# A change to a kernel

A Trainium2 kernel in Tile for eight cores. Each change is traced through the code before it is run; then its result is given, and at the end why.

## The inputs

From the reference program:

~~~python
kernel_name = 'mk_early_fusion_d1_tok_img768_r4_aaea8b'
~~~

The reference program's inputs, by name, type and shape, before any split over the cores:

~~~text
x: bfloat16 [8, 3, 96, 96]
txt: bfloat16 [8, 128, 192]
L0_tok_proj_w: bfloat16 [192, 768]
L0_tok_proj_b: bfloat16 [192]
L0_tok_pos_embed: bfloat16 [1, 36, 192]
L0_attn_e: bfloat16 [2, 512, 192]
L0_attn_p: bfloat16 [2, 512, 192]
L0_attn_ln_w: bfloat16 [192]
L0_attn_W_qk: bfloat16 [12, 192]
L0_attn_W_o: bfloat16 [192, 2304]
L0_attn_wte: bfloat16 [50257, 192]
L0_ffn_ln_w: bfloat16 [192]
L0_ffn_w_router: bfloat16 [192, 16]
L0_ffn_wi: bfloat16 [16, 192, 768]
L0_ffn_wo: bfloat16 [16, 768, 192]
~~~

## The kernel

This version passes the check below.

~~~python
import math
import concourse.bass as bass
from concourse import mybir
C8 = ("core_a", "core_b", "hbm")
BF = mybir.dt.bfloat16
F16 = mybir.dt.float16
F32 = mybir.dt.float32
ALU = mybir.AluOpType
ACTF = mybir.ActivationFunctionType
AX = mybir.AxisListType.X
E = 192
H = 12
NEXP = 16
V = 50257
NW = 9408
G8 = [list(range(8))]
EPS1, EPS2 = 1e-5, 1e-6
def input_shard_spec():
    return {
        "x": (C8, None, None, None),
        "txt": (C8, None, None),
        "L0_attn_W_o": (None, C8),
        "L0_attn_wte": (None, C8),
        "L0_ffn_wi": (C8, None, None),
        "L0_ffn_wo": (C8, None, None),
    }
def kernel(tc, ins, outs):
    nc = tc.nc
    out = outs[0]
    V_, A_, P_, T_, S_ = nc.vector, nc.scalar, nc.gpsimd, nc.tensor, nc.sync
    with tc.sbuf_pool(name="sb", bufs=1) as sb, tc.psum_pool(name="pw_", bufs=3) as pw_, tc.psum_pool(name="ps_", bufs=3) as ps_, tc.psum_pool(name="pa_", bufs=2) as pa_:
        ms = tc.manual_schedule()
        ms.__enter__()
        def st(shape, dt, name):
            return sb.tile(shape, dt, name=name)
        def ps(shape, dt, name, tag="w"):
            return {"w": pw_, "s": ps_, "a": pa_}[tag].tile(shape, dt, name=name, tag=tag)
        wsrc = st([128, 480], BF, "wsrc")
        def warm(n, tag="s"):
            junk = ps([128, 480], F32, "junk", tag)
            for i in range(n):
                T_.matmul(junk[:], ones[:], wsrc[:], start=True, stop=True)
        xs = st([48, 6, 96], BF, "xs")
        H_b = st([128, E], BF, "hb")
        rows = st([13, E], BF, "rows")
        rows_f = st([1, E], BF, "rows_f")
        pw = st([96, 2, 768], BF, "pw")
        wo_n = st([96, 2, 288], BF, "wo_n")
        pos = st([36, E], BF, "pos")
        pb = st([1, E], BF, "pb")
        rt = st([96, 2, NEXP], BF, "rt")
        lnf_row = st([128, E], BF, "lnf_row")
        def xload(q, c):
            q.dma_start(out=xs[16 * c : 16 * c + 16], in_=ins["x"][0, c].rearrange("(h q) w -> q h w", q=16))
        wte = ins["L0_attn_wte"][:].rearrange("r c -> (r c)")
        wt = st([128, NW], BF, "wt")
        wtv = wte[0 : 128 * NW].rearrange("(p f) -> p f", p=128)
        NWC = [0, 2400, 4800, 7200, NW]
        def wload(i):
            return S_.dma_start(out=wt[:, NWC[i] : NWC[i + 1]], in_=wtv[:, NWC[i] : NWC[i + 1]])
        xload(S_, 0)
        xload(A_, 1)
        xload(S_, 2)
        P_.dma_start(out=rows[0:12, :], in_=ins["L0_attn_W_qk"][:, :])
        A_.dma_start(out=pw[:], in_=ins["L0_tok_proj_w"][:].rearrange("(j p) d -> p j d", p=96))
        S_.dma_start(out=H_b[:], in_=ins["txt"][0])
        A_.preload_act_table_set("natural_log_exp_and_others")
        P_.dma_start(out=rows[12:13, :], in_=ins["L0_attn_ln_w"][:].unsqueeze(0))
        S_.dma_start(out=wo_n[:], in_=ins["L0_attn_W_o"][:].rearrange("(j p) d -> p j d", p=96))
        S_.dma_start(out=pos[:], in_=ins["L0_tok_pos_embed"][0])
        S_.dma_start(out=pb[:], in_=ins["L0_tok_proj_b"][:].unsqueeze(0))
        wload(0)
        wload(1)
        ones = st([128, 128], BF, "ones")
        V_.memset(ones[:], 1.0)
        V_.memset(wsrc[:], 0.0)
        warm(7)
        ident = st([128, 128], BF, "ident")
        P_.affine_select(ident[:], ones[:], pattern=[[-1, 128]], compare_op=ALU.is_equal, fill=0.0, base=0, channel_multiplier=1)
        epsc = st([128, 3], F32, "epsc")
        for i, v in enumerate((1e-10 / (1 + EPS1), 1e-5, 1e-11 / (1 + EPS2))):
            V_.memset(epsc[:, i : i + 1], v)
        zeros = st([128, 128], BF, "zeros")
        V_.memset(zeros[:], 0.0)
        mask = st([128, 128], BF, "mask")
        P_.affine_select(mask[:], zeros[:], pattern=[[-1, 128]], compare_op=ALU.is_ge, fill=-1e30, base=0, channel_multiplier=1)
        nreg = st([128, 2], F32, "nreg")
        P_.iota(nreg[:], pattern=[[36, 2]], base=1, channel_multiplier=1, allow_small_or_imprecise_dtypes=True)
        V_.reciprocal(nreg[:], nreg[:])
        vA = st([96, 2, 128], BF, "vA")
        P_.memset(vA[:], 0.0)
        PB = st([128, 6, 384], BF, "PB")
        P_.memset(PB[:, :, 164:220], 0.0)
        PAn = st([36, 6, 128], BF, "PAn")
        P_.memset(PAn[:], 0.0)
        for c in (164, 219):
            P_.memset(PB[:, :, c : c + 1], 1.0)
        for c in (36, 91):
            P_.memset(PAn[:, :, c : c + 1], 1.0)
        P_.dma_start(out=rows_f[:], in_=ins["L0_ffn_ln_w"][:].unsqueeze(0))
        P_.dma_start(out=rt[:], in_=ins["L0_ffn_w_router"][:].rearrange("(k p) e -> p k e", p=96))
        P_.dma_start(out=lnf_row[:], in_=ins["L0_ffn_ln_w"][:].partition_broadcast(128))
        cols = st([96, 2, 13], F32, "cols")
        w2 = st([96, 2, H], F32, "w2")
        lnAs = st([96, 2], F32, "lnAs")
        def small_rows(part):
            if part == 0:
                rps = small_rows.t = ps([96, 2, 14], BF, "rps")
                for k in range(2):
                    T_.transpose(rps[:, k, 0:13], rows[:, k * 96 : k * 96 + 96], ident[0:13, 0:13])
                return
            V_.tensor_copy(cols[:], small_rows.t[:, :, 0:13])
            V_.tensor_mul(w2[:], cols[:, :, 0:H], cols[:, :, 12:13].to_broadcast([96, 2, H]))
            A_.activation(w2[:], w2[:], ACTF.Square, scale=float((1.0 / math.sqrt(E)) ** 0.5 * (1 + EPS1) ** -0.5))
            V_.tensor_scalar(lnAs[:], cols[:, :, 12], float((1 + EPS1) ** -0.5), None, ALU.mult)
        xhT = st([96, 2, 164], BF, "xhT")
        vT = st([96, 2, 128], BF, "vT")
        qw = st([96, 2, H, 164], BF, "qw")
        def stats(src, n, dst, name):
            s6 = st([128, 6], F32, "s6" + name)
            V_.bn_stats(s6[0:n], src)
            V_.bn_aggr(dst, s6[0:n])
        ln = {}
        def ln_stats(c, n, src):
            mv = st([128, 2], F32, f"mv{c}")
            stats(src, n, mv[0:n], f"a{c}")
            rs = st([128, 1], F32, f"rs{c}")
            A_.activation(rs[0:n], mv[0:n, 1:2], ACTF.Ln, bias=epsc[0:n, 0:1])
            A_.activation(rs[0:n], rs[0:n], ACTF.Exp, scale=-0.5)
            ln[c] = (mv, rs)
        def ln_norm(c, n, src):
            mv, rs = ln[c]
            xh = ln[c] = st([128, E], BF, f"xh{c}")
            V_.tensor_scalar(xh[0:n], src, mv[0:n, 0:1], rs[0:n], ALU.subtract, ALU.mult)
        def ln_trans(c, n):
            xh = ln[c]
            xtp = ps([96, 2, 128], BF, "xtp")
            for k in range(2):
                T_.transpose(xtp[:, k, 0:n], xh[0:n, k * 96 : k * 96 + 96], ident[0:n, 0:n])
            ln[c] = xtp
        def ln_evac(c, n):
            lo, hi = (36, 164) if c else (0, 36)
            V_.tensor_copy(xhT[:, :, lo:hi], ln[c][:, :, 0:n])
        def make_vT(c, n):
            for k in range(2):
                A_.mul(vT[:, k, :] if c else vA[:, k, 0:36], ln[c][:, k, 0:n], lnAs[:, k : k + 1])
            if c == 0:
                P_.tensor_copy(vA[:, :, 92:128], vA[:, :, 0:36])
        def make_qw(lo, hi, hs, eng=V_):
            nh = hs.stop - hs.start
            eng.tensor_tensor(
                qw[:, :, hs, lo:hi],
                xhT[:, :, lo:hi].unsqueeze(2).to_broadcast([96, 2, nh, hi - lo]),
                w2[:, :, hs].unsqueeze(3).to_broadcast([96, 2, nh, hi - lo]),
                ALU.mult,
            )
        fsel = st([128, 3, 24, 6], BF, "fsel")
        P_.memset(fsel[:], 1.0)
        P_.affine_select(fsel[:], fsel[:], pattern=[[8, 3], [-1, 24], [-24, 6]], compare_op=ALU.is_equal, fill=0.0, base=0, channel_multiplier=1)
        nego = st([128, 128], BF, "nego")
        P_.memset(nego[:], -(2.0**-16))
        xp = st([48, 576], BF, "xp")
        xpv = xp[:].rearrange("p (w h v) -> p w h v", w=16, h=6)
        V_.tensor_copy(xpv[:], xs[:].rearrange("p h (v w) -> p w h v", w=16))
        small_rows(0)
        xT = st([96, 2, 4, 36], BF, "xT")
        for hf in range(2):
            xps = ps([96, 4, 3, 12], F32, "xps")
            for th in range(3):
                T_.matmul(xps[:, :, th, :].rearrange("p f c -> p c f"), xp[:, th * 192 + hf * 96 : th * 192 + hf * 96 + 96], ident[0:48, 0:48], start=True, stop=True)
            (V_.tensor_copy if hf else A_.copy)(
                xT[:, hf].rearrange("p d (c r) -> p d c r", r=3),
                xps[:].rearrange("p f t c -> p (f t) c").rearrange("p (r d) c -> p d c r", d=4),
            )
        projT = st([96, 8, E], BF, "projT")
        pjs = []
        def projtrans(g):
            pt = ps([96, 4, E], BF, "pt", "s")
            for c in range(4):
                for j in range(2):
                    T_.transpose(pt[:, c, j * 96 : j * 96 + 96], pw[:, j, (4 * g + c) * 96 : (4 * g + c + 1) * 96], ident[0:96, 0:96])
            pjs.append(pt)
        warm(2)
        projtrans(0)
        ln_stats(1, 128, H_b[:])
        small_rows(1)
        A_.copy(projT[:, 0:4, :], pjs[0][:])
        projtrans(1)
        warm(2)
        ln_norm(1, 128, H_b[:])
        ln_trans(1, 128)
        V_.tensor_copy(projT[:, 4:8, :], pjs[1][:])
        wop = ps([96, 3, E], BF, "wop")
        for m in range(3):
            for j in range(2):
                T_.transpose(wop[:, m, j * 96 : j * 96 + 96], wo_n[:, j, m * 96 : m * 96 + 96], ident[0:96, 0:96])
        hA = ps([36, E], F32, "hA", "a")
        for db in range(4):
            for hf in range(2):
                T_.matmul(hA[:], xT[:, hf, db, :], projT[:, db * 2 + hf, :], start=(db == 0 and hf == 0), stop=False)
        T_.matmul(hA[:], ident[0:36, 0:36], pos[:], start=False, stop=False)
        T_.matmul(hA[:], ones[0:1, 0:36], pb[:], start=False, stop=True)
        wol = st([96, 3 * E], BF, "wol")
        A_.copy(wol[:], wop[:].rearrange("p m d -> p (m d)"))
        ln_evac(1, 128)
        make_qw(36, 164, slice(0, 3))
        A_.copy(wt[0:1, NWC[2] : NWC[2] + 1], wol[0:1, 0:1])
        ln_stats(0, 36, hA[:])
        make_vT(1, 128)
        woT = st([96, 8, 3 * E], BF, "woT")
        with tc.collective(replica_groups=G8, shared_outs=[woT[:]], sems=1) as cc:
            (recv,) = cc.sems
            inc = cc.remote_dma_broadcast_einops(woT[:], wol[:], remote_sem=recv, repeat="R p f -> S p R f")
            cc.wait_inc(recv, inc, acquire=[woT[:]])
        for i in range(2, 4):
            wload(i)
        wt2 = st([81, 24], BF, "wt2")
        S_.dma_start(out=wt2[:], in_=wte[128 * NW : V * 24].rearrange("(p f) -> p f", p=81))
        wi = st([96, 2, 2, 768], BF, "wi")
        S_.dma_start(out=wi[:], in_=ins["L0_ffn_wi"][:].rearrange("e (k p) f -> p e k f", p=96))
        wo = st([128, 2, 6, E], BF, "wo")
        S_.dma_start(out=wo[:], in_=ins["L0_ffn_wo"][:].rearrange("e (p f) d -> p e f d", p=128))
        woh = woT[:].rearrange("p r f -> p (r f)").rearrange("p (h k d) -> p h k d", h=H, k=2)
        for g in range(1, 4):
            make_qw(36, 164, slice(3 * g, 3 * g + 3), P_)
        ln_norm(0, 36, hA[:])
        Hh = st([128, E], F32, "Hh")
        A_.copy(Hh[0:36, :], hA[:])
        nm = st([128, H], F32, "nm")
        lB = st([128, H], F32, "lB")
        rB = st([128, H], F32, "rB")
        sBs = {}
        def seg(h):
            return PB[:, h // 2, 220:384] if h % 2 else PB[:, h // 2, 0:164]
        def parts(g):
            for i0, n in ((0, 2), (1, 1)):
                odd = (3 * g + i0) % 2
                yield slice(i0, i0 + 2 * n - 1, 2), slice(3 * g + i0, 3 * g + i0 + 2 * n - 1, 2), (36 if odd else 0), (0 if odd else 128), n
        def scoresB(g):
            sB = sBs[g] = ps([128, 3, 164], F32, "sB", "s")
            for si, sh, tx, im, n in parts(g):
                o = sB[:, si, tx : tx + 128]
                T_.matmul(o, ident[:], mask[:].unsqueeze(1).to_broadcast([128, n, 128]), start=True, stop=False)
                for k in range(2):
                    T_.matmul(o, xhT[:, k, 36:164], qw[:, k, sh, 36:164], start=False, stop=(k == 1))
        def scoresBA(g):
            for si, sh, tx, im, n in parts(g):
                for k in range(2):
                    T_.matmul(sBs[g][:, si, im : im + 36], xhT[:, k, 36:164], qw[:, k, sh, 0:36], start=(k == 0), stop=(k == 1))
        def maxB(g):
            hs = slice(3 * g, 3 * g + 3)
            V_.tensor_reduce(nm[:, hs], sBs[g][:], axis=AX, op=ALU.max, negate=True)
        def expB(g):
            for i in range(3):
                h = 3 * g + i
                A_.activation(seg(h), sBs[g][:, i, :], ACTF.Exp, bias=nm[:, h : h + 1], accum_out=lB[:, h : h + 1])
        def normB(g):
            hs = slice(3 * g, 3 * g + 3)
            V_.reciprocal(rB[:, hs], lB[:, hs])
            for i in range(3):
                h = 3 * g + i
                (P_ if i == 2 and g < 3 else V_).tensor_scalar(seg(h), seg(h), rB[:, h : h + 1], None, ALU.mult)
        PA = st([36, 6, 2, 36], BF, "PA")
        mA = st([36, H], F32, "mA")
        tA = st([36, H, 36], F32, "tA")
        lA = st([36, 6, 2], F32, "lA")
        sA_ = []
        def scoresA():
            sA = ps([36, H, 36], F32, "sA")
            sA_.append(sA)
            T_.matmul(sA[:], ident[0:36, 0:36], mask[0:36, 0:36].unsqueeze(1).to_broadcast([36, H, 36]), start=True, stop=False)
            for k in range(2):
                T_.matmul(sA[:], xhT[:, k, 0:36], qw[:, k, :, 0:36], start=False, stop=(k == 1))
        def softA0():
            V_.tensor_reduce(mA[:], sA_[0][:], axis=AX, op=ALU.max)
            V_.tensor_tensor(tA[:], sA_[0][:], mA[:].unsqueeze(2).to_broadcast([36, H, 36]), ALU.subtract)
            A_.activation(PA[:].rearrange("p a b c -> p (a b) c"), tA[:], ACTF.Exp)
        def softA1():
            V_.tensor_reduce(lA[:], PA[:], axis=AX, op=ALU.add)
            V_.reciprocal(lA[:], lA[:])
            for j in range(2):
                P_.tensor_tensor(PAn[:, :, 92 * j : 92 * j + 36], PA[:, :, j, :], lA[:, :, j : j + 1].to_broadcast([36, 6, 36]), ALU.mult)
        UA = st([128, 6, E], BF, "UA")
        UB = st([128, H, E], BF, "UB")
        ups = {}
        def makeUB(g):
            up = ups[g] = ps([128, 2, E], F32, "up")
            for k in range(2):
                T_.matmul(up[:], vT[:, k, :], woh[:, 2 * g : 2 * g + 2, k, :], start=(k == 0), stop=(k == 1))
        def evUB(g, act):
            (A_.copy if act else V_.tensor_copy)(UB[:, 2 * g : 2 * g + 2, :], ups[g][:])
        def makeUA(g):
            up = ps([128, 2, E], F32, "upA")
            for j in range(2):
                for k in range(2):
                    T_.matmul(up[64 * j : 64 * j + 64], vA[:, k, 64 * j : 64 * j + 64], woh[:, 4 * g + j : 4 * g + j + 3 : 2, k, :], start=(k == 0), stop=(k == 1))
            (V_.tensor_copy if g == 1 else A_.copy)(UA[:, 2 * g : 2 * g + 2, :], up[:])
        wsum = ps([128, 24 * 20], F32, "wsum", "a")
        wsi = [0]
        def wte_row(n):
            for i in range(wsi[0], wsi[0] + n):
                T_.matmul(wsum[0:1], nego[:, 0:1], wt[:, 480 * i : 480 * i + 480], start=(i == 0), stop=False)
            wsi[0] += n
        wacc = ps([128, 3], F32, "wacc", "a")
        NCH = 36
        def wte_sum(i0, i1):
            for i in range(i0, i1):
                a = 4800 + i * 128
                T_.matmul(wacc[:, i % 3 : i % 3 + 1], wt[:, a : a + 128], ones[:, 0:1], start=(i == 0), stop=(i == NCH - 1))
        PTA = st([128, 6, 164], BF, "PTA")
        PTB = st([128, H, 128], BF, "PTB")
        def transB(g, act):
            pt = ps([128, 3, 128], BF, "ptb", "s")
            for i in range(3):
                h = 3 * g + i
                T_.transpose(pt[:, i, :], seg(h)[:, 36:164] if h % 2 else seg(h)[:, 0:128], ident[:])
            (A_.copy if act else V_.tensor_copy)(PTB[:, 3 * g : 3 * g + 3, :], pt[:])
        def transBA(p0, p1, act):
            pt = ps([128, 3, 128], BF, "ptba", "s")
            for p in range(p0, p1):
                T_.transpose(pt[:, p - p0, :], PB[:, p, 128:256], ident[:])
            (A_.copy if act else V_.tensor_copy)(PTA[:, p0:p1, 36:164], pt[:, 0 : p1 - p0, :])
        def transA(act):
            pt = ps([128, 6, 36], BF, "pta", "s")
            for p in range(6):
                T_.transpose(pt[:, p, :], PAn[:, p, :], ident[0:36, 0:36])
            (A_.copy if act else V_.tensor_copy)(PTA[:, :, 0:36], pt[:])
        aB = ps([128, E], F32, "aB", "a")
        acc = {1: aB}
        def attend(g):
            for h in range(3 * g, 3 * g + 3):
                T_.matmul(aB[:], PTB[:, h, :], UB[:, h, :], start=(h == 0), stop=False)
        def attendA(c):
            lo, hi = (36, 164) if c else (0, 36)
            if c == 0:
                acc[0] = ps([36, E], F32, "aA", "a")
            for p in range(6):
                T_.matmul(acc[c][:], PTA[:, p, lo:hi], UA[:, p, :], start=(c == 0 and p == 0), stop=(p == 5))
        wte_row(2)
        scoresB(0)
        ln_trans(0, 36)
        ln_evac(0, 36)
        make_vT(0, 36)
        wte_row(2)
        make_qw(0, 36, slice(0, 3))
        scoresBA(0)
        scoresB(1)
        maxB(0)
        lfp = ps([96, 2], F32, "lfp")
        for k in range(2):
            T_.matmul(lfp[:, k : k + 1], rows_f[:, k * 96 : k * 96 + 96], ones[0:1, 0:1], start=True, stop=True)
        lnF_ = st([96, 2], F32, "lnF")
        A_.copy(lnF_[:], lfp[:])
        rts = st([96, 2, NEXP], BF, "rts")
        for k in range(2):
            A_.mul(rts[:, k, :], rt[:, k, :], lnF_[:, k : k + 1])
        lnFs = st([96, 2], F32, "lnFs")
        A_.mul(lnFs[:], lnF_[:], float((1 + EPS2) ** -0.5))
        make_qw(0, 36, slice(3, 6))
        wte_row(1)
        scoresBA(1)
        expB(0)
        make_qw(0, 36, slice(6, 12))
        maxB(1)
        expB(1)
        wte_row(1)
        scoresB(2)
        scoresBA(2)
        maxB(2)
        expB(2)
        scoresA()
        softA0()
        wte_row(1)
        scoresB(3)
        scoresBA(3)
        wte_row(1)
        iota = st([128, 512], F16, "iota")
        P_.iota(iota[:], pattern=[[1, 512]], base=0, channel_multiplier=0, allow_small_or_imprecise_dtypes=True)
        tab = st([1, 8, 2], F16, "tab")
        P_.iota(tab[:], pattern=[[32, 8], [256, 2]], base=-1, channel_multiplier=0, allow_small_or_imprecise_dtypes=True)
        thr = st([128, 2, 2, 8, 2], F32, "thr")
        P_.iota(thr[:], pattern=[[32, 2], [0, 2], [32, 8], [256, 2]], base=32, channel_multiplier=0, allow_small_or_imprecise_dtypes=True)
        thr = thr[:].rearrange("p i c a b -> p i c (a b)")
        onesh = st([1, 128], F16, "onesh")
        P_.memset(onesh[:], 1.0)
        identh = st([128, 128], F16, "identh")
        P_.tensor_copy(identh[:], ident[:])
        jrow = st([1, 128], F16, "jrow")
        P_.iota(jrow[:].rearrange("o (a b) -> o a b", a=8), pattern=[[32, 8], [1, 16]], base=0, channel_multiplier=0, allow_small_or_imprecise_dtypes=True)
        iR = st([128, 4], F32, "iR")
        P_.iota(iR[:].rearrange("p (a b) -> p a b", a=2), pattern=[[256, 2], [16, 2]], base=0, channel_multiplier=0, allow_small_or_imprecise_dtypes=True)
        normB(0)
        maxB(3)
        expB(3)
        makeUB(0)
        makeUB(1)
        wte_row(1)
        makeUB(2)
        normB(1)
        transB(0, False)
        transBA(0, 1, False)
        wte_row(1)
        wte_sum(0, NCH)
        evUB(0, False)
        evUB(1, True)
        evUB(2, True)
        normB(2)
        transB(1, False)
        transBA(1, 3, False)
        wsm = st([128, 3], BF, "wsm")
        V_.tensor_scalar(wsm[:], wacc[:], -(2.0**-16), None, ALU.mult)
        wsv = wsum[0:1].rearrange("o (r c) -> o c r", c=24)
        for j in range(3):
            T_.matmul(wsv[:, :, 0:6], wsm[:, j : j + 1], fsel[:, j], start=False, stop=False)
        T_.matmul(wsv[:, :, 0], nego[0:81, 0:1], wt2[:], start=False, stop=True)
        avb = st([1, 24], BF, "avb")
        with nc.allow_low_precision("rounded once, as the gathered mean is"):
            V_.tensor_reduce(avb[:], wsv, axis=AX, op=ALU.add)
        avg = st([1, 8, 24], BF, "avg")
        with tc.collective(replica_groups=G8, shared_outs=[avg[:]], sems=1) as cc:
            (recv,) = cc.sems
            inc = cc.remote_dma_broadcast_einops(avg[:], avb[:], remote_sem=recv, repeat="R p f -> S p R f")
            cc.wait_inc(recv, inc, acquire=[avg[:]])
        makeUB(3)
        evUB(3, True)
        attend(0)
        normB(3)
        makeUB(4)
        evUB(4, True)
        transB(2, False)
        transBA(3, 4, True)
        attend(1)
        makeUB(5)
        evUB(5, True)
        transB(3, False)
        softA1()
        transBA(4, 6, True)
        attend(2)
        attend(3)
        tri = st([128, 128], BF, "tri")
        P_.affine_select(tri[:], ones[:], pattern=[[1, 128]], compare_op=ALU.is_ge, fill=0.0, base=0, channel_multiplier=-1)
        sel = st([128, 2, 2, 82], BF, "sel")
        P_.memset(sel[:], 1.0)
        for c, off in ((0, 0), (1, 36)):
            P_.affine_select(sel[:, c], sel[:, c], pattern=[[-1, 2], [-2, 82]], compare_op=ALU.is_equal, fill=0.0, base=off, channel_multiplier=1)
        mv = st([128, 2, 2], F32, "mvb")
        P_.memset(mv[:], 1.0)
        hc = st([128, 2, E], BF, "hc")
        P_.memset(hc[:, 0, :], 0.0)
        P_.tensor_scalar(lnf_row[:], lnf_row[:], float((1 + EPS2) ** -0.5), None, ALU.mult)
        avp = ps([96, 2], F32, "avp")
        for k in range(2):
            T_.matmul(avp[:, k : k + 1], avg[0:1].rearrange("p r f -> p (r f)")[:, k * 96 : k * 96 + 96], ones[0:1, 0:1], start=True, stop=True)
        V_.tensor_scalar(vA[:, :, 36], avp[:], 65536.0 / V, None, ALU.mult)
        V_.tensor_copy(vA[:, :, 91], vA[:, :, 36])
        transA(False)
        makeUA(0)
        makeUA(1)
        makeUA(2)
        attendA(0)
        attendA(1)
        h2 = st([128, 2, E], F32, "h2")
        warm(6)
        cs = ((0, 36, Hh[0:36, :]), (1, 128, H_b[:]))
        s6 = st([128, 2, 6], F32, "s6")
        for c, n, src in cs:
            V_.scalar_tensor_tensor(h2[0:n, c, :], acc[c][:], nreg[0:n, c : c + 1], src, ALU.mult, ALU.add)
            V_.bn_stats(s6[0:n, c, :], h2[0:n, c, :])
        for c, n, _ in cs:
            V_.bn_aggr(mv[0:n, c, :], s6[0:n, c, :])
        for c, n, _ in cs:
            V_.tensor_scalar(hc[0:n, c, :], h2[0:n, c, :], mv[0:n, c, 0:1], None, ALU.subtract)
        rr = st([128, 2, 2], F32, "rr")
        nzT = st([96, 2, 256], BF, "nzT")
        for k in range(2):
            nzp = ps([96, 256], BF, "nzp")
            for c in (1, 0):
                T_.transpose(nzp[:, c * 128 : c * 128 + 128], hc[:, c, k * 96 : k * 96 + 96], ident[:])
            (V_.tensor_copy, A_.copy)[k](nzT[:, k, :], nzp[:])
        warm(1)
        for i in range(2):
            A_.activation(rr[:, i, :], mv[:, :, 1], ACTF.Ln, bias=epsc[:, i + 1 : i + 2])
        A_.activation(rr[:], rr[:], ACTF.Exp, scale=-0.5)
        lg = ps([128, 2, NEXP], F32, "lg")
        for c in range(2):
            for k in range(2):
                T_.matmul(lg[:, c, :], nzT[:, k, c * 128 : c * 128 + 128], rts[:, k, :], start=(k == 0), stop=(k == 1))
        warm(1)
        mx = st([128, 2], F32, "mx")
        V_.tensor_reduce(mx[:], lg[:], axis=AX, op=ALU.max)
        mxb = mx[:].unsqueeze(2).to_broadcast([128, 2, NEXP])
        oh = st([128, 2, NEXP], BF, "oh")
        V_.tensor_tensor(oh[:], lg[:], mxb, ALU.is_equal)
        ls = st([128, 2, NEXP], F32, "ls")
        V_.tensor_tensor(ls[:], lg[:], mxb, ALU.subtract)
        p = st([128, 2], F32, "p")
        for c in range(2):
            A_.activation(ls[:, c, :], ls[:, c, :], ACTF.Exp, scale=rr[:, 1, c : c + 1], accum_out=p[:, c : c + 1])
        prp = ps([128, 2, NEXP], F32, "prp")
        tabr = tab[:].rearrange("o a b -> o (a b)")
        T_.matmul(prp[:], onesh[:], tabr.unsqueeze(1).to_broadcast([1, 2, NEXP]), start=True, stop=False)
        T_.matmul(prp[:, 0, :], tri[0:36, :], oh[0:36, 0, :], start=False, stop=False)
        T_.matmul(prp[:, 1, :], ones[0:36, :], oh[0:36, 0, :], start=False, stop=False)
        T_.matmul(prp[:, 1, :], tri[:], oh[:, 1, :], start=False, stop=True)
        warm(6)
        g_ = st([128, 2, NEXP], F32, "g_")
        V_.tensor_tensor(g_[:], prp[:], thr[:, 0], ALU.is_ge)
        V_.scalar_tensor_tensor(g_[:], g_[:], 4096.0, prp[:], ALU.mult, ALU.add)
        V_.reciprocal(p[:], p[:])
        V_.tensor_tensor(g_[:], g_[:], oh[:], ALU.mult)
        sc = st([128, 2], F32, "sc")
        V_.tensor_mul(sc[:], p[:], rr[:, 1, :])
        slot = st([128, 2], F32, "slot")
        V_.tensor_reduce(slot[:], g_[:], axis=AX, op=ALU.add)
        FX = 130
        fl = st([128, 2], BF, "fl")
        def dispatch(slot, tg, flag=None):
            D = [st([36, 512], BF, "DA" + tg), st([128, 512], BF, "DB" + tg)]
            xd = st([96, 8, FX], BF, "xd" + tg)
            xr = st([96, 8, FX], BF, "xr" + tg)
            for c, n in ((1, 128), (0, 36)):
                V_.tensor_scalar(D[c][:], iota[0:n], slot[0:n, c : c + 1], sc[0:n, c : c + 1], ALU.is_equal, ALU.mult)
            if flag is not None:
                V_.tensor_scalar(fl[:], slot[:], 2048.0, None, ALU.is_gt)
            if flag is None:
                V_.memset(xd[:, :, 128:130], 0.0)
            xdv = xd[:, :, 0:128].rearrange("p r (e k c) -> p k e r c", e=2, k=2)
            xdp = ps([96, 2, 8, 32], F32, "xdp" + tg, "s")
            for c, n in ((1, 128), (0, 36)):
                T_.matmul(xdp[:], hc[0:n, c, 0:96], D[c][:], start=(c == 1), stop=(c == 0))
            V_.tensor_scalar(xdv[:, 0], xdp[:], lnFs[:, 0:1], None, ALU.mult)
            if flag is not None:
                flag(xd)
            xdq = [ps([96, 8, 32], F32, "xdq" + tg, "w") for e in range(2)]
            for e in range(2):
                for c, n in ((1, 128), (0, 36)):
                    T_.matmul(xdq[e][:], hc[0:n, c, 96:192], D[c][:, e * 256 : e * 256 + 256], start=(c == 1), stop=(c == 0))
            A_.mul(xdv[:, 1, 0], xdq[0][:], lnFs[:, 1:2])
            V_.tensor_scalar(xdv[:, 1, 1], xdq[1][:], lnFs[:, 1:2], None, ALU.mult)
            with tc.collective(replica_groups=G8, shared_outs=[xr[:]], sems=1) as cc:
                (recv,) = cc.sems
                inc = cc.remote_dma_broadcast_einops(xr[:], xd[:], remote_sem=recv, rearrange="R p S f -> S p R f")
                cc.wait_inc(recv, inc, acquire=[xr[:]])
            return xr
        def combine_mat(slot, tg):
            slh = st([128, 2], F16, "slh" + tg)
            V_.tensor_copy(slh[:], slot[:])
            slp = ps([128, 164], F32, "slp" + tg)
            for c, n, lo, hi in ((0, 36, 0, 36), (1, 128, 36, 164)):
                T_.matmul(slp[:, lo:hi], slh[0:n, c : c + 1].to_broadcast([n, 128]), identh[0:n, 0:n], start=True, stop=True)
            sls = st([128, 164], F16, "sls" + tg)
            V_.tensor_copy(sls[:], slp[:])
            DT = st([128, 4, 164], BF, "DT" + tg)
            for r in range(4):
                V_.tensor_scalar(DT[:, r, :], sls[:], jv[:, r : r + 1], None, ALU.is_equal)
            return DT
        def experts(xr, tg):
            xrv = xr[:, :, 0:128].rearrange("p r (e k c) -> p e k r c", e=2, k=2)
            hT = st([128, 2, 6, 2, 8, 16], BF, "hT" + tg)
            rsend = st([128, 4, E], BF, "rsend" + tg)
            ret = st([128, 4, E], BF, "ret" + tg)
            for e in range(2):
                for f in range(6):
                    hp = ps([128, 8, 32], F32, "hp" + tg, "s" if f % 2 else "w")
                    for k in range(2):
                        T_.matmul(hp[:], wi[:, e, k, f:768:6], xrv[:, e, k], start=(k == 0), stop=(k == 1))
                    o = hT[:, e, f].rearrange("p q b c -> p b q c")
                    i_ = hp[:].rearrange("p b (q c) -> p b q c", q=2)
                    if f % 2:
                        V_.tensor_scalar(o, i_, 0.0, None, ALU.max)
                    else:
                        A_.activation(o, i_, ACTF.Relu)
            for e in range(2):
                for q in range(2):
                    yp = ps([128, E], F32, "yp" + tg)
                    for f in range(6):
                        T_.matmul(yp[:], hT[:, e, f, q], wo[:, e, f, :], start=(f == 0), stop=(f == 5))
                    if q:
                        V_.tensor_copy(rsend[:, e * 2 + q, :], yp[:])
                    else:
                        A_.copy(rsend[:, e * 2 + q, :], yp[:])
            with tc.collective(replica_groups=G8, shared_outs=[ret[:]], sems=1) as cc:
                (recv,) = cc.sems
                inc = cc.remote_dma_broadcast_einops(ret[:], rsend[:], remote_sem=recv, rearrange="R (S a) b c -> S (R a) b c")
                cc.wait_inc(recv, inc, acquire=[ret[:]])
            return ret
        def set_flag(xd):
            flp = ps([96, 1], F32, "flp")
            T_.matmul(flp[:], ones[0:36, 0:96], fl[0:36, 0:1], start=True, stop=False)
            T_.matmul(flp[:], ones[:, 0:96], fl[:, 1:2], start=False, stop=True)
            A_.copy(xd[:, :, 128:130], flp[:].unsqueeze(2).to_broadcast([96, 8, 2]))
        xr = dispatch(slot, "0", set_flag)
        s1 = st([128, 2], F32, "s1")
        V_.tensor_scalar(s1[:], rr[:, 0, :], 1.0, None, ALU.add)
        b1 = st([128, 2], F32, "b1")
        V_.scalar_tensor_tensor(b1[:], mv[:, :, 0], -1.0, rr[:, 0, :], ALU.mult, ALU.mult)
        prs = st([128, 2, NEXP], F32, "prs")
        A_.copy(prs[:], prp[:])
        warm(4)
        jps = ps([128, 1], F32, "jps")
        T_.matmul(jps[:], jrow[:], onesh[0:1, 0:1], start=True, stop=True)
        jv = st([128, 4], F32, "jv")
        V_.tensor_scalar(jv[:], iR[:], jps[:, 0:1], None, ALU.add)
        DT = combine_mat(slot, "0")
        warm(3)
        bas = st([128, 2, E], F32, "bas")
        for c, n in ((0, 36), (1, 128)):
            A_.activation(bas[0:n, c, :], h2[0:n, c, :], ACTF.Identity, bias=b1[0:n, c : c + 1], scale=s1[0:n, c : c + 1])
        base = st([128, 2, 2, E], BF, "base")
        def split_base():
            for c, n in ((0, 36), (1, 128)):
                P_.tensor_copy(base[0:n, c, 0, :], bas[0:n, c, :])
                P_.tensor_sub(base[0:n, c, 1, :], bas[0:n, c, :], base[0:n, c, 0, :])
        split_base()
        nov = st([1, 1], F32, "nov")
        V_.tensor_reduce(nov[:], xr[0:1, :, 128], axis=AX, op=ALU.max)
        novi = st([1, 1], mybir.dt.int32, "novi")
        V_.tensor_copy(novi[:], nov[:])
        ret = experts(xr, "0")
        cps = [ps([82, E], F32, "cp", "a") for par in range(2)]
        def add_base(first):
            for par in range(2):
                i = 0
                for lh in range(2):
                    for c, n in ((0, 36), (1, 128)):
                        T_.matmul(cps[par][:], sel[0:n, c, par, :], base[0:n, c, lh, :], start=(first and i == 0), stop=False)
                        i += 1
        add_base(True)
        warm(2)
        over = nc.values_load(novi[0:1, 0:1], min_val=0, max_val=1 << 20)
        with tc.If(over > 0):
            gt = st([128, 2, NEXP], F32, "gt")
            slot2 = st([128, 2], F32, "slot2")
            V_.tensor_tensor(gt[:], prs[:], thr[:, 0], ALU.is_lt)
            V_.scalar_tensor_tensor(gt[:], gt[:], 4096.0, prs[:], ALU.mult, ALU.add)
            gu = st([128, 2, NEXP], F32, "gu")
            V_.tensor_tensor(gu[:], prs[:], thr[:, 1], ALU.is_ge)
            V_.scalar_tensor_tensor(gt[:], gu[:], 4096.0, gt[:], ALU.mult, ALU.add)
            V_.tensor_scalar(gt[:], gt[:], -32.0, None, ALU.add)
            V_.tensor_tensor(gt[:], gt[:], oh[:], ALU.mult)
            V_.tensor_reduce(slot2[:], gt[:], axis=AX, op=ALU.add)
            pu = st([128, 2], F32, "pu")
            V_.tensor_tensor(gu[:], gu[:], oh[:], ALU.mult)
            V_.tensor_reduce(pu[:], gu[:], axis=AX, op=ALU.add)
            V_.tensor_mul(pu[:], pu[:], sc[:])
            xr2 = dispatch(slot2, "1")
            DT2 = combine_mat(slot2, "1")
            ret2 = experts(xr2, "1")
            for c, n, lo, hi in ((0, 36, 0, 36), (1, 128, 36, 164)):
                u = st([128, E], F32, f"u{c}")
                V_.tensor_mul(u[0:n], hc[0:n, c, :], lnf_row[0:n])
                V_.tensor_scalar(bas[0:n, c, :], u[0:n], pu[0:n, c : c + 1], None, ALU.mult)
                cp2 = ps([128, E], F32, "cp2")
                for r in range(4):
                    T_.matmul(cp2[0:n], DT2[:, r, lo:hi], ret2[:, r, :], start=(r == 0), stop=(r == 3))
                V_.tensor_tensor(bas[0:n, c, :], bas[0:n, c, :], cp2[0:n], ALU.add)
            split_base()
            add_base(False)
        for par in range(2):
            for r in range(4):
                T_.matmul(cps[par][:], DT[:, r, par:164:2], ret[:, r, :], start=False, stop=(r == 3))
        fin = st([82, 2, E], BF, "fin")
        V_.tensor_copy(fin[:, 0, :], cps[0][:])
        A_.copy(fin[:, 1, :], cps[1][:])
        gF = st([82, 8, 2 * E], BF, "gF")
        ov = out.rearrange("b (i c) e -> i b (c e)", c=2)
        halves = ((S_, 0, 16), (A_, 16, 38), (S_, 38, 60), (A_, 60, 82))
        with tc.collective(replica_groups=G8, shared_outs=[gF[lo:hi] for _, lo, hi in halves], sems=4) as cc:
            incs = [
                cc.remote_dma_broadcast_einops(gF[lo:hi], fin[lo:hi].rearrange("p c d -> p (c d)"), remote_sem=sem, repeat="R p f -> S p R f")
                for sem, (_, lo, hi) in zip(cc.sems, halves)
            ]
            for sem, inc, (_, lo, hi) in zip(cc.sems, incs, halves):
                cc.wait_inc(sem, inc, acquire=[gF[lo:hi]])
        for q, lo, hi in halves:
            q.dma_start(out=ov[lo:hi], in_=gF[lo:hi])
        ms.__exit__(None, None, None)
~~~

## The check

Each version is built for the chip and then run in the instruction-level simulator with its race detector on. The run must end, and the outputs must be finite and agree with the reference within bounds. A version can fail by a data race, a semaphore race, a deadlock, NaN or inf, wrong values, a read of memory that it has not written, or a refusal by the build. The simulator fills memory that was never written with NaN and refuses most reads of bytes that still belong to an earlier tile. Tile gives a tile its slot at its first write; tiles of one tag take their slots in the order in which the code first writes them, while other ready work may be reordered; a deadlock over slots is found when the kernel is built.

## Change 1, to the kernel above

~~~diff
--- before.py
+++ after.py
@@ -70,6 +70,8 @@
         S_.dma_start(out=pos[:], in_=ins["L0_tok_pos_embed"][0])
         S_.dma_start(out=pb[:], in_=ins["L0_tok_proj_b"][:].unsqueeze(0))
         wload(0)
+        S_.dma_start(out=rows_f[:], in_=ins["L0_ffn_ln_w"][:].unsqueeze(0))
+        S_.dma_start(out=rt[:], in_=ins["L0_ffn_w_router"][:].rearrange("(k p) e -> p k e", p=96))
         wload(1)
         ones = st([128, 128], BF, "ones")
         V_.memset(ones[:], 1.0)
@@ -97,9 +99,6 @@
             P_.memset(PB[:, :, c : c + 1], 1.0)
         for c in (36, 91):
             P_.memset(PAn[:, :, c : c + 1], 1.0)
-        P_.dma_start(out=rows_f[:], in_=ins["L0_ffn_ln_w"][:].unsqueeze(0))
-        P_.dma_start(out=rt[:], in_=ins["L0_ffn_w_router"][:].rearrange("(k p) e -> p k e", p=96))
-        P_.dma_start(out=lnf_row[:], in_=ins["L0_ffn_ln_w"][:].partition_broadcast(128))
         cols = st([96, 2, 13], F32, "cols")
         w2 = st([96, 2, H], F32, "w2")
         lnAs = st([96, 2], F32, "lnAs")
@@ -124,6 +123,8 @@
         def ln_stats(c, n, src):
             mv = st([128, 2], F32, f"mv{c}")
             stats(src, n, mv[0:n], f"a{c}")
+            if c == 0:
+                V_.tensor_copy(wt[0:1, NWC[2] : NWC[2] + 1], mv[0:1, 0:1])
             rs = st([128, 1], F32, f"rs{c}")
             A_.activation(rs[0:n], mv[0:n, 1:2], ACTF.Ln, bias=epsc[0:n, 0:1])
             A_.activation(rs[0:n], rs[0:n], ACTF.Exp, scale=-0.5)
@@ -204,7 +205,7 @@
         A_.copy(wol[:], wop[:].rearrange("p m d -> p (m d)"))
         ln_evac(1, 128)
         make_qw(36, 164, slice(0, 3))
-        A_.copy(wt[0:1, NWC[2] : NWC[2] + 1], wol[0:1, 0:1])
+        make_qw(36, 164, slice(3, 4), P_)
         ln_stats(0, 36, hA[:])
         make_vT(1, 128)
         woT = st([96, 8, 3 * E], BF, "woT")
@@ -220,46 +221,61 @@
         S_.dma_start(out=wi[:], in_=ins["L0_ffn_wi"][:].rearrange("e (k p) f -> p e k f", p=96))
         wo = st([128, 2, 6, E], BF, "wo")
         S_.dma_start(out=wo[:], in_=ins["L0_ffn_wo"][:].rearrange("e (p f) d -> p e f d", p=128))
+        S_.dma_start(out=lnf_row[:], in_=ins["L0_ffn_ln_w"][:].partition_broadcast(128))
         woh = woT[:].rearrange("p r f -> p (r f)").rearrange("p (h k d) -> p h k d", h=H, k=2)
-        for g in range(1, 4):
-            make_qw(36, 164, slice(3 * g, 3 * g + 3), P_)
-        ln_norm(0, 36, hA[:])
+        for lo in (4, 6, 9):
+            make_qw(36, 164, slice(lo, min(lo // 3 * 3 + 3, 12)), P_)
         Hh = st([128, E], F32, "Hh")
-        A_.copy(Hh[0:36, :], hA[:])
+        nmt = st([128, H], F32, "nmt")
         nm = st([128, H], F32, "nm")
+        cf = st([128, H], F32, "cf")
+        lT = st([128, H], F32, "lT")
         lB = st([128, H], F32, "lB")
         rB = st([128, H], F32, "rB")
         sBs = {}
-        def seg(h):
-            return PB[:, h // 2, 220:384] if h % 2 else PB[:, h // 2, 0:164]
-        def parts(g):
-            for i0, n in ((0, 2), (1, 1)):
-                odd = (3 * g + i0) % 2
-                yield slice(i0, i0 + 2 * n - 1, 2), slice(3 * g + i0, 3 * g + i0 + 2 * n - 1, 2), (36 if odd else 0), (0 if odd else 128), n
+        def segT(h):
+            return PB[:, h // 2, 256:384] if h % 2 else PB[:, h // 2, 0:128]
+        def segI(h):
+            return PB[:, h // 2, 220:256] if h % 2 else PB[:, h // 2, 128:164]
         def scoresB(g):
-            sB = sBs[g] = ps([128, 3, 164], F32, "sB", "s")
-            for si, sh, tx, im, n in parts(g):
-                o = sB[:, si, tx : tx + 128]
-                T_.matmul(o, ident[:], mask[:].unsqueeze(1).to_broadcast([128, n, 128]), start=True, stop=False)
-                for k in range(2):
-                    T_.matmul(o, xhT[:, k, 36:164], qw[:, k, sh, 36:164], start=False, stop=(k == 1))
-        def scoresBA(g):
-            for si, sh, tx, im, n in parts(g):
-                for k in range(2):
-                    T_.matmul(sBs[g][:, si, im : im + 36], xhT[:, k, 36:164], qw[:, k, sh, 0:36], start=(k == 0), stop=(k == 1))
+            sB = sBs[g] = ps([128, 3, 128], F32, "sB", "s")
+            T_.matmul(sB[:], ident[:], mask[:].unsqueeze(1).to_broadcast([128, 3, 128]), start=True, stop=False)
+            for k in range(2):
+                T_.matmul(sB[:], xhT[:, k, 36:164], qw[:, k, 3 * g : 3 * g + 3, 36:164], start=False, stop=(k == 1))
         def maxB(g):
-            hs = slice(3 * g, 3 * g + 3)
-            V_.tensor_reduce(nm[:, hs], sBs[g][:], axis=AX, op=ALU.max, negate=True)
+            V_.tensor_reduce(nmt[:, 3 * g : 3 * g + 3], sBs[g][:], axis=AX, op=ALU.max, negate=True)
         def expB(g):
             for i in range(3):
                 h = 3 * g + i
-                A_.activation(seg(h), sBs[g][:, i, :], ACTF.Exp, bias=nm[:, h : h + 1], accum_out=lB[:, h : h + 1])
-        def normB(g):
-            hs = slice(3 * g, 3 * g + 3)
+                A_.activation(segT(h), sBs[g][:, i, :], ACTF.Exp, bias=nmt[:, h : h + 1], accum_out=lT[:, h : h + 1])
+        sBI = []
+        def scoresI(q):
+            sI = ps([128, 6, 36], F32, "sI", "s")
+            sBI.append(sI)
+            for k in range(2):
+                T_.matmul(sI[:], xhT[:, k, 36:164], qw[:, k, 6 * q : 6 * q + 6, 0:36], start=(k == 0), stop=(k == 1))
+        def maxI(q):
+            hs = slice(6 * q, 6 * q + 6)
+            V_.tensor_reduce(nm[:, hs], sBI[q][:], axis=AX, op=ALU.max, negate=True)
+            V_.tensor_tensor(nm[:, hs], nm[:, hs], nmt[:, hs], ALU.min)
+        def expI(q):
+            for h in range(6 * q, 6 * q + 6):
+                A_.activation(segI(h), sBI[q][:, h - 6 * q, :], ACTF.Exp, bias=nm[:, h : h + 1], accum_out=lB[:, h : h + 1])
+        def corr(q):
+            hs = slice(6 * q, 6 * q + 6)
+            V_.tensor_sub(cf[:, hs], nm[:, hs], nmt[:, hs])
+            A_.activation(cf[:, hs], cf[:, hs], ACTF.Exp)
+            V_.tensor_mul(lT[:, hs], lT[:, hs], cf[:, hs])
+        def normB(q, pool):
+            hs = slice(6 * q, 6 * q + 6)
+            V_.tensor_add(lB[:, hs], lB[:, hs], lT[:, hs])
             V_.reciprocal(rB[:, hs], lB[:, hs])
-            for i in range(3):
-                h = 3 * g + i
-                (P_ if i == 2 and g < 3 else V_).tensor_scalar(seg(h), seg(h), rB[:, h : h + 1], None, ALU.mult)
+            V_.tensor_mul(cf[:, hs], cf[:, hs], rB[:, hs])
+            for h in range(6 * q, 6 * q + 6):
+                (P_ if h in pool else V_).tensor_scalar(segT(h), segT(h), cf[:, h : h + 1], None, ALU.mult)
+            for o in range(2):
+                v = PB[:, 3 * q : 3 * q + 3, 220:256] if o else PB[:, 3 * q : 3 * q + 3, 128:164]
+                P_.tensor_tensor(v, v, rB[:, 6 * q + o : 6 * q + 6 : 2].unsqueeze(2).to_broadcast([128, 3, 36]), ALU.mult)
         PA = st([36, 6, 2, 36], BF, "PA")
         mA = st([36, H], F32, "mA")
         tA = st([36, H, 36], F32, "tA")
@@ -313,7 +329,7 @@
             pt = ps([128, 3, 128], BF, "ptb", "s")
             for i in range(3):
                 h = 3 * g + i
-                T_.transpose(pt[:, i, :], seg(h)[:, 36:164] if h % 2 else seg(h)[:, 0:128], ident[:])
+                T_.transpose(pt[:, i, :], segT(h), ident[:])
             (A_.copy if act else V_.tensor_copy)(PTB[:, 3 * g : 3 * g + 3, :], pt[:])
         def transBA(p0, p1, act):
             pt = ps([128, 3, 128], BF, "ptba", "s")
@@ -336,44 +352,40 @@
                 acc[0] = ps([36, E], F32, "aA", "a")
             for p in range(6):
                 T_.matmul(acc[c][:], PTA[:, p, lo:hi], UA[:, p, :], start=(c == 0 and p == 0), stop=(p == 5))
-        wte_row(2)
+        wte_row(1)
         scoresB(0)
-        ln_trans(0, 36)
-        ln_evac(0, 36)
-        make_vT(0, 36)
-        wte_row(2)
-        make_qw(0, 36, slice(0, 3))
-        scoresBA(0)
+        maxB(0)
+        expB(0)
         scoresB(1)
-        maxB(0)
-        lfp = ps([96, 2], F32, "lfp")
-        for k in range(2):
-            T_.matmul(lfp[:, k : k + 1], rows_f[:, k * 96 : k * 96 + 96], ones[0:1, 0:1], start=True, stop=True)
-        lnF_ = st([96, 2], F32, "lnF")
-        A_.copy(lnF_[:], lfp[:])
-        rts = st([96, 2, NEXP], BF, "rts")
-        for k in range(2):
-            A_.mul(rts[:, k, :], rt[:, k, :], lnF_[:, k : k + 1])
-        lnFs = st([96, 2], F32, "lnFs")
-        A_.mul(lnFs[:], lnF_[:], float((1 + EPS2) ** -0.5))
-        make_qw(0, 36, slice(3, 6))
-        wte_row(1)
-        scoresBA(1)
-        expB(0)
-        make_qw(0, 36, slice(6, 12))
+        ln_norm(0, 36, hA[:])
         maxB(1)
         expB(1)
         wte_row(1)
+        ln_trans(0, 36)
+        ln_evac(0, 36)
+        make_qw(0, 36, slice(0, 6))
+        wte_row(2)
         scoresB(2)
-        scoresBA(2)
         maxB(2)
         expB(2)
+        make_qw(0, 36, slice(6, 12))
+        make_vT(0, 36)
+        A_.copy(Hh[0:36, :], hA[:])
+        wte_row(2)
+        scoresI(0)
+        maxI(0)
+        expI(0)
+        scoresB(3)
+        maxB(3)
+        expB(3)
+        wte_row(1)
+        scoresI(1)
+        maxI(1)
+        expI(1)
+        corr(0)
+        corr(1)
         scoresA()
-        softA0()
-        wte_row(1)
-        scoresB(3)
-        scoresBA(3)
-        wte_row(1)
+        normB(0, (2, 5))
         iota = st([128, 512], F16, "iota")
         P_.iota(iota[:], pattern=[[1, 512]], base=0, channel_multiplier=0, allow_small_or_imprecise_dtypes=True)
         tab = st([1, 8, 2], F16, "tab")
@@ -389,26 +401,33 @@
         P_.iota(jrow[:].rearrange("o (a b) -> o a b", a=8), pattern=[[32, 8], [1, 16]], base=0, channel_multiplier=0, allow_small_or_imprecise_dtypes=True)
         iR = st([128, 4], F32, "iR")
         P_.iota(iR[:].rearrange("p (a b) -> p a b", a=2), pattern=[[256, 2], [16, 2]], base=0, channel_multiplier=0, allow_small_or_imprecise_dtypes=True)
-        normB(0)
-        maxB(3)
-        expB(3)
+        softA0()
+        wte_row(1)
         makeUB(0)
         makeUB(1)
+        transB(0, False)
+        transBA(0, 2, False)
+        normB(1, (8, 11))
+        makeUB(2)
+        evUB(0, True)
+        evUB(1, True)
+        wte_sum(0, 18)
         wte_row(1)
-        makeUB(2)
-        normB(1)
-        transB(0, False)
-        transBA(0, 1, False)
+        transB(1, False)
+        transBA(2, 3, False)
+        evUB(2, True)
+        attend(0)
+        makeUB(3)
         wte_row(1)
-        wte_sum(0, NCH)
-        evUB(0, False)
-        evUB(1, True)
-        evUB(2, True)
-        normB(2)
-        transB(1, False)
-        transBA(1, 3, False)
+        evUB(3, True)
+        transB(2, False)
+        transBA(3, 5, False)
+        wte_sum(18, NCH)
         wsm = st([128, 3], BF, "wsm")
         V_.tensor_scalar(wsm[:], wacc[:], -(2.0**-16), None, ALU.mult)
+        attend(1)
+        makeUB(4)
+        evUB(4, True)
         wsv = wsum[0:1].rearrange("o (r c) -> o c r", c=24)
         for j in range(3):
             T_.matmul(wsv[:, :, 0:6], wsm[:, j : j + 1], fsel[:, j], start=False, stop=False)
@@ -421,22 +440,13 @@
             (recv,) = cc.sems
             inc = cc.remote_dma_broadcast_einops(avg[:], avb[:], remote_sem=recv, repeat="R p f -> S p R f")
             cc.wait_inc(recv, inc, acquire=[avg[:]])
-        makeUB(3)
-        evUB(3, True)
-        attend(0)
-        normB(3)
-        makeUB(4)
-        evUB(4, True)
-        transB(2, False)
-        transBA(3, 4, True)
-        attend(1)
+        softA1()
         makeUB(5)
         evUB(5, True)
-        transB(3, False)
-        softA1()
-        transBA(4, 6, True)
+        transB(3, True)
+        transBA(5, 6, True)
         attend(2)
-        attend(3)
+        transA(False)
         tri = st([128, 128], BF, "tri")
         P_.affine_select(tri[:], ones[:], pattern=[[1, 128]], compare_op=ALU.is_ge, fill=0.0, base=0, channel_multiplier=-1)
         sel = st([128, 2, 2, 82], BF, "sel")
@@ -448,14 +458,23 @@
         hc = st([128, 2, E], BF, "hc")
         P_.memset(hc[:, 0, :], 0.0)
         P_.tensor_scalar(lnf_row[:], lnf_row[:], float((1 + EPS2) ** -0.5), None, ALU.mult)
+        lfp = ps([96, 2], F32, "lfp")
+        for k in range(2):
+            T_.matmul(lfp[:, k : k + 1], rows_f[:, k * 96 : k * 96 + 96], ones[0:1, 0:1], start=True, stop=True)
+        lnF_ = st([96, 2], F32, "lnF")
+        V_.tensor_copy(lnF_[:], lfp[:])
+        rts = st([96, 2, NEXP], BF, "rts")
+        for k in range(2):
+            V_.tensor_scalar(rts[:, k, :], rt[:, k, :], lnF_[:, k : k + 1], None, ALU.mult)
+        lnFs = st([96, 2], F32, "lnFs")
+        V_.tensor_scalar(lnFs[:], lnF_[:], float((1 + EPS2) ** -0.5), None, ALU.mult)
         avp = ps([96, 2], F32, "avp")
         for k in range(2):
             T_.matmul(avp[:, k : k + 1], avg[0:1].rearrange("p r f -> p (r f)")[:, k * 96 : k * 96 + 96], ones[0:1, 0:1], start=True, stop=True)
-        V_.tensor_scalar(vA[:, :, 36], avp[:], 65536.0 / V, None, ALU.mult)
-        V_.tensor_copy(vA[:, :, 91], vA[:, :, 36])
-        transA(False)
+        V_.tensor_scalar(vA[:, :, 36:92:55], avp[:].unsqueeze(2).to_broadcast([96, 2, 2]), 65536.0 / V, None, ALU.mult)
         makeUA(0)
         makeUA(1)
+        attend(3)
         makeUA(2)
         attendA(0)
         attendA(1)
~~~

### Trace

1. Hunks in order.
 - `rows_f` and `rt` loads move to the `S_` queue, between `wload(0)` and `wload(1)`. The `lnf_row` load moves to `S_`, after the `wo` load.
 - `ln_stats(0)` gains a DVE write to `wt[0:1, 4800]`. The ACT write there, from `wol`, goes.
 - Text rows of `qw` on Pool are split as heads 3, 4–5, 6–8 and 9–11.
 - `sB` becomes [128,3,128] (tag "s"). New `sI` [128,6,36] (tag "s"). New SBUF `nmt`, `cf`, `lT`. Image scores get their own max, exp and correction.
 - The main sequence is reordered: `Hh` copy, `wte_row`, `wte_sum` (now in two halves), `attend`, `transA`, `softA1`.
 - `lfp`, `lnF_`, `rts`, `lnFs` move late, the last three onto DVE. `vA` columns 36 and 91 are written by one instruction.

2. Moved loads. `rows_f` is first read by the `lfp` matmuls and `rt` by `rts`, both now late; the DMAs that write them are issued near the top under the same names. `lnf_row` is written by `S_.dma_start(out=lnf_row[:]...` before `P_.tensor_scalar(lnf_row[:]...`. Each read has a traced writer, so Tile adds the wait.

3. Does the probe write to `wt` corrupt the table? `ln_stats(0, 36, hA[:])` writes element 4800 of row 0, and `wload(2)` comes later in the code and covers 4800 to 7199. That write-after-write is tracked, and the DMA lands last. `mv[0:1, 0:1]` is written by `bn_aggr` just before. The right value stands when `wte_sum` reads it.

4. Coverage of `qw`. For lo = 4 the end is 4//3*3+3 = 6, for 6 it is 9, for 9 it is 12. With slices 0–3 and 3–4, all heads 0..11 are written for columns 36:164. Columns 0:36 come from slices 0–6 and 6–12, the first before `scoresI(0)`, the second before `scoresI(1)` and `scoresA`. No head is read unwritten.

5. Is the split softmax right? Text probabilities use `nmt` = -maxT. `nm` = min(-maxI, -maxT) = -max. `cf` = exp(nm - nmt) = exp(maxT - max), at most 1. The denominator is lB + lT·cf; text is scaled by cf·rB and image by rB. The diagonal is unmasked, so maxT is finite. For q = 0, `normB` handles h 0..5; for the image part it takes `PB[:, 0:3, 128:164]` with heads 0,2,4 and `220:256` with heads 1,3,5, matching `segI`. The arithmetic agrees with the old form.

6. Layout in `PB`. Even head: text 0:128, image 128:164. Odd: image 220:256, text 256:384. Columns 164:220 keep the zeros and the ones at 164 and 219. `transBA` reads 128:256, all written. `transBA(0,2)` and `(2,3)` need heads 0–5, normalised by `normB(0)`; `(3,5)` and `(5,6)` follow `normB(1)`. Pool touches only SBUF operands here.

7. Counts. New `wte_row` arguments: 1+1+2+2+1+1+1+1 = 10, so 10·480 = 4800 columns, as before. `wte_sum(0,18)` and `(18,36)` cover 36 chunks, with start at i = 0 and stop at 35. Both totals hold.

8. Tag "s", 3 slots: sB0, sB1, sB2, sI0, sB3, sI1, ptb and so on. Each is read by its max and exp before the next one but two is written; the transposes evacuate at once. No shortage. Tag "w", 3 slots: `sA` is last read in `softA0`, placed before `makeUB(0)`. up0, up1 and up2 then fill three slots, and `evUB(0)` and `evUB(1)` come before `makeUB(3)`. That also closes.

9. Tag "a", 2 slots: `tc.psum_pool(name="pa_", bufs=2)`. First writes in code order: `hA`, `wsum` (first `wte_row(1)`), `wacc` (`wte_sum(0, 18)`), `aB` (`attend(0)`), `aA`, and last the two `cp` tiles (`add_base(True)`). `hA` ends at `A_.copy(Hh[0:36, :], hA[:])`, which precedes `wte_sum(0, 18)`, so `wacc` takes hA's slot. Now `wsum` and `wacc` hold both.

10. Can `attend(0)` get a slot for `aB`? Its first matmul is `T_.matmul(aB[:], PTB[:, h, :], UB[:, h, :], start=(h == 0)...`. `wacc` is released after `V_.tensor_scalar(wsm[:], wacc[:]...`, which needs `wte_sum(18, NCH)`. That is TensorE work written after `attend(0)`, `makeUB(3)`, `transB(2)` and `transBA(3, 5)`. `wsum` is released later still, after the `avb` reduce, which itself needs matmuls on `wsm`. Neither release can come before later TensorE instructions.

11. Before the change, `wte_sum(0, NCH)`, the `wsm` read and the `avb` reduce all stood ahead of `attend(0)`, so `aB` found a free slot. Now, with TensorE work kept in code order, `attend(0)` waits for wacc's release, the release waits for `wte_sum(18, NCH)`, and that stands behind `attend(0)` on the same engine. The Trainium skill's TensorE page says matmuls start and complete in program order, and only weight loads are pulled ahead; the chip would not pass the blocked matmul.

12. Could reordering at build time break the cycle? Chunks 18 to 35 do not depend on `attend(0)`, so a scheduler that lifts them would free `wacc`. The kernel opens `tc.manual_schedule()`, whose name and the hand placement of `warm` and `wte_row` point to code order being kept. Its body is not printed, so this part stays an inference.

13. Remaining places. `vA[:, :, 36:92:55]` names columns 36 and 91, shape [96,2,2], matching the broadcast of `avp`; only one PSUM input is used. `transA` follows `softA1`. `aA` comes after the `avb` reduce, so its slot is free. `rts` and `lnFs` are written before the router and dispatch.

14. Weighing: data, values and first writes all hold. The one serious finding is the slot cycle on tag "a": three simultaneously needed accumulators, `wsum`, `wacc` and `aB`, in two slots. Under code order it would be met when the kernel is built, before any value is computed. The forecast is a deadlock, with doubt only over whether the schedule may lift `wte_sum(18, NCH)`.

Verdict before the run: it deadlocks (chance of passing: 30 in 100).

### Result

The version deadlocked.

~~~text
concourse.bass_interp.DeadlockException: Deadlock detected!
Tile aB_309 (needed by I-481, InstMatmult from kernel.py::348) is waiting for a slot of tag 'a' of pool 'pa_' (bufs=2); all of that tag's slots are held by wacc_306, wsum_305.
If the tiles on a line above must be live at the same time, raise bufs= for their tag or give some of them another tag.
Core 0, ins I-482, InstMatmult from kernel.py::348 deadlocked waiting for instruction I-481, InstMatmult from kernel.py::348 to start in instruction I-482
Core 0, ins I-483, InstMatmult from kernel.py::348 deadlocked waiting for instruction I-482, InstMatmult from kernel.py::348 to start in instruction I-483
Core 0, ins I-485, InstMatmult from kernel.py::305 deadlocked waiting for instruction I-483, InstMatmult from kernel.py::348 to start in instruction I-485
Core 0, ins I-486, InstMatmult from kernel.py::305 deadlocked waiting for instruction I-485, InstMatmult from kernel.py::305 to start in instruction I-486
Core 0, ins I-487, InstMatmult from kernel.py::318 deadlocked waiting for instruction I-486, InstMatmult from kernel.py::305 to start in instruction I-487
Core 0, ins I-488, InstTensorCopy from kernel.py::307 deadlocked waiting for instruction I-486, InstMatmult from kernel.py::305 to complete in instruction I-488
Core 0, ins I-490, InstMatmult from kernel.py::332 deadlocked waiting for instruction I-487, InstMatmult from kernel.py::318 to start in instruction I-490
Core 0, ins I-491, InstMatmult from kernel.py::332 deadlocked waiting for instruction I-490, InstMatmult from kernel.py::332 to start in instruction I-491
Core 0, ins I-492, InstMatmult from kernel.py::332 deadlocked waiting for instruction I-491, InstMatmult from kernel.py::332 to start in instruction I-492
Core 0, ins I-492, InstMatmult from kernel.py::332 deadlocked waiting for instruction I-490, InstMatmult from kernels/tile
~~~

## Trying a fix

Steps 10 and 11 found it: `I-481` is the first matmul of `attend(0)`, and its tile `aB_309` waits while `wacc_306` and `wsum_305` hold tag 'a'. Waiting to start behind it, `I-485` and `I-486` are `makeUB(3)`, and `I-487` is `wte_row(1)`.

~~~diff
--- before.py
+++ after.py
@@ -417,5 +417,4 @@
         transBA(2, 3, False)
         evUB(2, True)
-        attend(0)
         makeUB(3)
         wte_row(1)
@@ -426,4 +425,5 @@
         wsm = st([128, 3], BF, "wsm")
         V_.tensor_scalar(wsm[:], wacc[:], -(2.0**-16), None, ALU.mult)
+        attend(0)
         attend(1)
         makeUB(4)
~~~

With `attend(0)` written after the `wsm` read, every `wacc` matmul and its last reader stand before the first write of `aB`, so one slot of tag 'a' is free. `wsum` keeps the other until the `avb` reduce, which precedes `aA`. No tile or matmul is added, and `attend(0)` still precedes `attend(1)`, so `start` stays first. The remaining risk is a hidden fault in the new softmax or in tags 's' and 'w', whose evacuations all precede reuse. Chance of passing: 88 in 100.

The patched version passed the check.

The run confirms that the slot cycle on tag "a" is gone and that no second fault stood behind it for the check; the patched version was not run on a chip. The patch cures the fault. It gives up the early place of `attend(0)`, ahead of `makeUB(3)` and the second half of `wte_sum`, and keeps the rest of the change.

## Why change 1 failed

A tile's first write waits until a slot of its tag is released, and under this schedule the TensorE instructions behind that write wait too. The waiting rule comes from the message, the order of the releases from the code. The original kernel was protected because `wte_sum(0, NCH)`, the `wsm` read and the `avb` reduce all stood before `attend(0)`.

On a chip. The build stops while the instructions are being ordered, so no program exists and nothing reaches a chip.

The trace in hindsight. The forecast was right, and by the true cause. Steps 9, 10 and 11 decided it, and they hold: the first writes on the two slots, the releases that need later TensorE work, and the cycle in code order. Recounted against the code: the `wte_row` arguments sum to 10, 10·480 = 4800, 36 chunks cover the rest, and the `qw` head slices meet without a gap and end at 12. Step 12 rested on the unprinted body of `tc.manual_schedule()`. The result settles that doubt: the matmuls wait for one another to start in code order, and nothing lifts `wte_sum(18, NCH)`. The trace named no second fault, and the patched version passed without meeting one.

To carry over. When a change under a manual schedule moves the first write of a tile earlier, or the last use of an older tile of its tag later, list the tiles of the tag that are still live at that write. If they fill all its slots, at least one must be releasable without that write: neither its last use nor any work that this use waits for may stand behind the write in an engine's order or need its result. Here the releasing read is on VectorE, and the matmuls that it needs are what stand behind `attend(0)`.
